# A change to a kernel

A Trainium2 kernel in raw Bass. Each change is traced through the code before it is run; then its result is given, and at the end why.

## The inputs

The reference program's inputs, by name, type and shape:

~~~text
x: float32 [64, 64, 1024]
itok_B_3_7: int32 [64]
itok_B_4_50: int32 [64]
L0_cond_A: float32 [8, 1024, 16]
L0_cond_B: float32 [8, 16, 1024]
L0_ffn_W_base: float32 [1024, 1024]
L0_ffn_b_base: float32 [1024]
L0_ffn_lora_A: float32 [16, 8, 1024]
L0_ffn_lora_B: float32 [16, 1024, 8]
L0_ffn_router_W: float32 [16, 1024]
L0_ffn_router_b: float32 [16]
L0_ffn_domain_prior: float32 [16]
L0_ffn_active: int32 [4]
L1_cond_A: float32 [64, 1024, 16]
L1_cond_B: float32 [64, 16, 1024]
L1_ffn_W: float32 [1024, 1024]
L1_ffn_b: float32 [1024]
L1_ffn_A: float32 [4, 8, 1024]
L1_ffn_Bm: float32 [4, 1024, 8]
L1_ffn_Wr: float32 [4, 1024]
~~~

## The kernel

This version passes the check below. Parts that the changes do not touch are left out, as marked.

~~~python
from contextlib import ExitStack
import concourse.bass as bass
from concourse import mybir
F32 = mybir.dt.float32
F32R = mybir.dt.float32r
BF16 = mybir.dt.bfloat16
I32 = mybir.dt.int32
ALU = mybir.AluOpType
ACT = mybir.ActivationFunctionType
AX = mybir.AxisListType
P = 128
D = 1024
KT = D // P
SEQS = 64
LEN = 64
RANK = 16
GROUP = 8
STEPS = SEQS // GROUP
TOK = GROUP * LEN
HALF = TOK // 2
HSEQ = GROUP // 2
HR_ = HSEQ * RANK
ADAPT0 = 8
EXP = 4
ER = 8
LR = EXP * ER
FC = EXP * (ER + 1)
HC = P + LR + 2
CH = 4
KC = KT // CH
TT = TOK // P
SLOT = KT * RANK
PACK = KT * (2 * ER + 1) + 2
SLOTS = 2 * CH
SPARE = SLOTS - 1
WRING = 3
WIDE = D + FC
WIDE_PARTS = ((slice(0, 384), 0), (slice(768, WIDE), 1), (slice(384, 768), 2))
F_PART = 1
F_AT = D - 768
QUARTERS = (2, 3, 0, 1)
EPS = 1e-12
# ... lines 43 to 46 left out
def two_layer_adapter_lora(nc, x_in, id0_row, all_ids, a0, b0_tab, ab1_tab, w0, w1, exp0, exp0_rows,
                           exp1_in, exp1_rows, bias, identity, marks, out):
    with ExitStack() as ctx:
        def sb(name, shape, dt=F32):
            return ctx.enter_context(nc.sbuf_tensor(name, shape, dt))
        def split(name, shape):
            return sb(name + "_hi", shape, F32R), sb(name + "_lo", shape, F32R)
        def sem(name):
            return ctx.enter_context(nc.semaphore(name))
        def bank(name):
            return ctx.enter_context(nc.psum_tensor(name, [P, 512], F32))
        xraw = [sb(f"xraw{i}", [P, KT, TOK]) for i in range(2)]
        slots = [t[:, KC * i:KC * (i + 1), :].rearrange("p k t -> p (k t)") for t in xraw for i in range(CH)]
        xs = split("xs", [P, KT, HALF])
        abraw = sb("abraw", [P, GROUP, 2, SLOT])
        b0raw = sb("b0raw", [P, GROUP, SLOT])
        bst = split("bst", [P, KT, 4, HR_])
        a1s = split("a1s", [P, KT, GROUP * RANK])
# ... lines 65 to 77 left out
        f0s = sb("f0s", [P, 2, FC], F32R)
        f1s = sb("f1s", [P, 2, 2, FC], F32R)
        lp = sb("lp", [P, TT * P + HR_])
        lg = sb("lg", [P, TT, EXP])
        mx = sb("mx", [P, TT])
        ex = sb("ex", [P, TT, EXP])
        rs = sb("rs", [P, 2, TT])
        ident = sb("ident", [P, P])
# ... lines 86 to 88 left out
        idi = sb("idi", [P, 2, STEPS], I32)
        idf = sb("idf", [P, 2, STEPS])
        ids = sb("ids", [1, 2 * SEQS + EXP], I32)
        cb = sb("cb", [P, 2, EXP])
        bia = sb("bia", [P, 2, KT])
        bsum = sb("bsum", [P, KT])
        hr_hi, hr_lo = hr[:, :, 0, :], hr[:, :, 1, :]
        exp1_hi, exp1_lo = (w[:, :, D:WIDE] for w in w1s)
        zs = hsb[:].rearrange("p a n -> p (a n)")[:, 0:TT * FC].rearrange("p (j e c) -> p j e c", j=TT, e=EXP)
        a0raw = m0f = rows_raw = slots[SPARE]
        w0raw = [slots[k] if k < SPARE else slots[CH - 1] for k in range(KT)]
        w1raw = [slots[CH + k % WRING] for k in range(KT)]
        exp0_raw = lp[:, 0:EXP * PACK].rearrange("p (e n) -> p e n", e=EXP)
        exp0_zl = exp0_raw[:, :, 0:KT * (ER + 1)].rearrange("p e (k c) -> p e k c", k=KT)
        exp0_cols = exp0_raw[:, :, KT * (ER + 1):PACK - 2].rearrange("p e (k r) -> p e k r", k=KT)
        exp0_routerb, exp0_prior = exp0_raw[:, :, PACK - 2], exp0_raw[:, :, PACK - 1]
        exp0s = tuple(t[:, 0:KT * FC].rearrange("p (k c) -> p k c", c=FC) for t in c0s)
        exp1_raw = cm[:, 0:KT * FC].rearrange("p (k c) -> p k c", c=FC)
        w0s = tuple(w[:, :, 0:D] for w in w1s)
        ps_p, ps_s, ps_z, ps_h, ps_t = (bank(n) for n in ("ps_p", "ps_s", "ps_z", "ps_h", "ps_t"))
        ps_d = [bank(f"ps_d{i}") for i in range(3)]
        ids_in, ident_in, marks_in, exp0_in, exp1_sem, rows_in, a0_in = (
            sem(n) for n in ("ids_in", "ident_in", "marks_in", "exp0_in", "exp1_in", "rows_in", "a0_in"))
        w0_in = [sem(f"w0_in{i}") for i in range(KT)]
        w1_in = [sem(f"w1_in{i}") for i in range(WRING)]
        x_in_sem = [sem(f"x_in{i}") for i in range(CH)]
        gathered = sem("gathered")
        stored = [sem(f"stored{i}") for i in range(CH)]
        init_done = sem("init_done")
        a0_hi, a0_lo, small_hi, small_lo, rows_hi, rows_lo = (
            sem(n) for n in ("a0_hi", "a0_lo", "small_hi", "small_lo", "rows_hi", "rows_lo"))
        w0_hi, w0_lo, w1_hi, w1_lo = (
            sem(n) for n in ("w0_hi", "w0_lo", "w1_hi", "w1_lo"))
        m0_done, m0_hi, m0_copy, m0_lo, m0t_done, m0t_hi, m0t_lo = (
            sem(n) for n in ("m0_done", "m0_hi", "m0_copy", "m0_lo", "m0t_done", "m0t_hi", "m0t_lo"))
        f0_done, f0_hi, f0_lo, bias_step, ln_done = (
            sem(n) for n in ("f0_done", "f0_hi", "f0_lo", "bias_step", "ln_done"))
        x_hi, x_lo, x_lo_dve, x_used = (sem(n) for n in ("x_hi", "x_lo", "x_lo_dve", "x_used"))
        b_hi, b_lo, a_hi, a_lo = (sem(n) for n in ("b_hi", "b_lo", "a_hi", "a_lo"))
# ... lines 128 to 138 left out
        def steps(eng, body, apart=1):
            body(0, 0, False)
            with eng.Fori(0, (STEPS - 1 - apart) // 2) as turn:
                for u in range(2):
                    body(2 * turn + (u + 1), (u + 1) % 2, False)
            for g in range(STEPS - apart, STEPS):
                body(g, g % 2, g == STEPS - 1)
        def b_quarter(tensor, q):
            return tensor[:, :, q, :].rearrange("p k (b r) -> p b k r", b=HSEQ)
        def b_raw(q):
            seqs = slice(0, HSEQ) if q >= 2 else slice(HSEQ, GROUP)
            raw = abraw[:, seqs, 0, :] if q in (1, 2) else b0raw[:, seqs, :]
            return raw.rearrange("p b (k r) -> p b k r", k=KT)
        a_raw = abraw[:, :, 1, :].rearrange("p b (k r) -> p b k r", k=KT)
        def after_step(eng, signal, count):
            if not (isinstance(count, int) and count == 0):
                eng.wait_ge(signal, count)
        @block.sync
        def _(sp):
            def load_x(g, par, i):
                sp.dma_start(xraw[par][:, KC * i:KC * (i + 1), :],
                             x_in[bass.ds(g, 1), :, KC * i:KC * (i + 1), :]
                             .rearrange("a p k t -> p (a k) t")).then_inc(x_in_sem[i], 16)
            def pick(g):
                return [(sp.value_load(ids[0:1, bass.ds(g * GROUP + b, 1)], min_val=0, max_val=ADAPT0 - 1),
                         sp.value_load(ids[0:1, bass.ds(g * GROUP + (SEQS + b), 1)],
                                       min_val=0, max_val=SEQS - 1)) for b in range(GROUP)]
            def gather(picks, seqs):
                for b in seqs:
                    n0, n1 = picks[b]
                    sp.dma_start(b0raw[:, b, :],
                                 b0_tab[bass.ds(n0, 1)].rearrange("a p n -> p (a n)")).then_inc(gathered, 16)
                    sp.dma_start(abraw[:, b, :, :].rearrange("p a n -> p (a n)"),
                                 ab1_tab[bass.ds(n1, 1)].rearrange("a p n -> p (a n)")).then_inc(gathered, 16)
            def expert(e):
                return sp.value_load(ids[0:1, 2 * SEQS + e:2 * SEQS + e + 1], min_val=0, max_val=15)
            sp.dma_start(ids[:], all_ids).then_inc(ids_in, 16)
            sp.dma_start(a0raw, a0).then_inc(a0_in, 16)
            for k in range(SPARE):
                sp.dma_start(w0raw[k], w0[k]).then_inc(w0_in[k], 16)
            sp.wait_ge(ids_in, 16)
            experts = [expert(e) for e in range(EXP)]
            for e, n in enumerate(experts):
                sp.dma_start(exp0_raw[:, e, :], exp0[bass.ds(n, 1)].rearrange("a p n -> p (a n)")
                             ).then_inc(exp0_in, 16)
            picks = pick(0)
            sp.wait_ge(w0_lo, CH)
            sp.dma_start(w0raw[SPARE], w0[SPARE]).then_inc(w0_in[SPARE], 16)
            sp.dma_start(ident[:], identity).then_inc(ident_in, 16)
            gather(picks, range(HSEQ))
            load_x(0, 0, 0)
            gather(picks, range(HSEQ, GROUP))
            load_x(0, 0, 1)
            sp.dma_start(exp1_raw.rearrange("p k c -> p (k c)"), exp1_in).then_inc(exp1_sem, 16)
            sp.dma_start(bia[:], bias).then_inc(exp1_sem, 16)
            load_x(0, 0, 2)
            sp.wait_ge(w0_lo, KT)
            load_x(0, 0, CH - 1)
            sp.dma_start(mark[:], marks).then_inc(marks_in, 16)
            sp.dma_start(idi[:], id0_row).then_inc(marks_in, 16)
            for k in range(KT):
                if k >= WRING:
                    sp.wait_ge(w1_lo, k - WRING + 1)
                sp.dma_start(w1raw[k], w1[k]).then_inc(w1_in[k % WRING], 16)
                if k == 4:
                    sp.wait_ge(m0t_done, 1)
                    for e, n in enumerate(experts):
                        r0 = E0ROWS[0].start + e * ER
                        sp.dma_start(rows_raw[r0:r0 + ER, :],
                                     exp0_rows[bass.ds(n, 1)].rearrange("a r o -> (a r) o")
                                     ).then_inc(rows_in, 16)
                    sp.dma_start(rows_raw[E1ROWS[0], :], exp1_rows).then_inc(rows_in, 16)
            picks = pick(1)
            sp.wait_ge(b_lo, 4)
            sp.wait_ge(a_lo, 1)
            gather(picks, range(GROUP))
            for i in range(CH):
                if i == 0:
                    sp.wait_ge(w1_lo, KT)
                if i == CH - 1:
                    sp.wait_ge(rows_lo, 2)
                load_x(1, 1, i)
            def body(g, par, last):
                ahead = not (isinstance(g, int) and g >= STEPS - 2)
# ... lines 223 to 236 left out
                if ahead:
                    sp.wait_ge(stored[CH - 1], 16 * g + 16)
                    load_x(g + 2, par, CH - 1)
            steps(sp, body, 3)
# ... lines 241 to 243 left out
        def _(pe):
            def product(acc, left, right, first=True, final=True):
                (lh, ll), (rh, rl) = left, right
                pe.matmul(acc, lh, rh, start=first, stop=False, skip_group_check=True)
                pe.matmul(acc, lh, rl, start=False, stop=False, skip_group_check=True)
                return pe.matmul(acc, ll, rh, start=False, stop=final, skip_group_check=True)
            def stacked(acc, high, low, right, first=True, final=True):
                n = right.shape[-1]
                pe.matmul(acc, high, right.rearrange("p a n -> p (a n)"), start=first, stop=False,
                          skip_group_check=True)
                return pe.matmul(acc[:, 0:n], low, right[:, 0, :], start=False, stop=final,
                                 skip_group_check=True)
            def part(pair, *index):
                return tuple(t[index] for t in pair)
            ALL = slice(None)
            def project(g, half):
                if half == 0:
                    pe.wait_ge(b_lo, 4 * g + 4)
                    after_step(pe, cm_done, g)
                for kc in range(CH):
                    first_step = isinstance(g, int) and g == 0
                    if half == 0 or first_step:
                        pe.wait_ge(x_lo, (CH * half if first_step else 6 * g + 2) + kc + 1)
                    elif kc % 2 == 0:
                        pe.wait_ge(x_lo, 6 * g + 6 + kc // 2 + 1)
                    else:
                        pe.wait_ge(x_lo_dve, 2 * g + (kc // 2 - 1))
                    for k in range(KC * kc, KC * (kc + 1)):
                        cols = tuple(t[:, k, 2 - 2 * half:4 - 2 * half, :].rearrange("p a n -> p (a n)")
                                     for t in bst)
                        mm = product(ps_p[:, half * HALF:(half + 1) * HALF], cols, part(xs, ALL, k, ALL),
                                     k == 0, k == KT - 1)
                    mm.then_inc(x_used, 1)
            pe.wait_ge(a0_lo, 1)
            for k in range(KT):
                pe.wait_ge(w0_lo, k + 1)
                for h in range(2):
                    mm = product(ps_d[h][:], part(a1s, ALL, k, ALL),
                                 tuple(w[:, k, h * 512:(h + 1) * 512] for w in w0s), k == 0, k == KT - 1)
            mm.then_inc(m0_done, 1)
            pe.wait_ge(small_lo, 1)
            for k in range(KT):
                mm = product(ps_z[:, 0:FC], part(a1s, ALL, k, ALL), part(exp0s, ALL, k, ALL),
                             k == 0, k == KT - 1)
            mm.then_inc(f0_done, 1)
            pe.wait_ge(m0_copy, 2)
            pe.wait_ge(ident_in, 16)
            for k in range(KT):
                to = ps_d[2] if k < KT // 2 else ps_t
                mm = pe.transpose(to[:, (k % 4) * P:(k % 4 + 1) * P], m0f[:, k * P:(k + 1) * P], ident[:])
            mm.then_inc(m0t_done, 1)
            project(0, 0)
            project(0, 1)
            pe.wait_ge(m0t_lo, 2)
            pe.wait_ge(small_lo, 4)
            pe.wait_ge(init_done, 2)
            def body(g, par, last):
                after_step(pe, h_sum, 2 * g)
                for k in range(KT):
                    high, low = (t[:, k, 1:3, :].rearrange("p a n -> p (a n)") for t in bst)
                    mm = stacked(ps_h[:, 0:2 * HC], high, low, hr[:, k, :, :],
                                 k == 0, k == KT - 1)
                mm.then_inc(h_done, 1)
                pe.wait_ge(sel_built, 2 * g + 2)
                pe.wait_ge(c0_lo, g + 1)
                after_step(pe, c1_done, g)
                for half in range(2):
                    cols = slice(half * HALF, (half + 1) * HALF)
                    pe.matmul(ps_s[:, cols], sel[:, half, :], c0s[0][:, cols], start=True, stop=False,
                              skip_group_check=True)
                    mm = pe.matmul(ps_s[:, cols], sel[:, half, :], c0s[1][:, cols], start=False, stop=True,
                                   skip_group_check=True)
                mm.then_inc(sel_done, 1)
                def wide(n):
                    cols, at = WIDE_PARTS[n]
                    for k in range(KT):
                        if isinstance(g, int) and g == 0 and n == 0:
                            pe.wait_ge(w1_lo, k + 1)
                        mm = product(ps_d[at][:, 0:cols.stop - cols.start], part(a1s, ALL, k, ALL),
                                     part(w1s, ALL, k, cols), k == 0, k == KT - 1)
                    mm.then_inc(m1_done, 1)
                def route(layer, coefs, weights):
                    for j in range(TT):
                        high, low = part(coefs, ALL, slice(j * P, (j + 1) * P))
                        mm = stacked(ps_z[:, j * 2 * FC:(j + 1) * 2 * FC], high, low,
                                     weights[:, j // 2, :, :] if layer else weights[:])
                    mm.then_inc(z_done, 1)
                def turn():
                    for j in range(TT):
                        at = j * P + (j // 2) * HR_
                        mm = pe.transpose(ps_t[:, j * P:(j + 1) * P], lp[:, at:at + P], ident[:])
                    mm.then_inc(t_done, 1)
                pe.wait_ge(a_lo, g + 1)
                after_step(pe, d_out, KT * g)
# ... lines 338 to 342 left out
                pe.wait_ge(k1_lo, g + 1)
                pe.wait_ge(f0_lo, 1)
                after_step(pe, l_done, 2 * g)
                route(0, k1, f0s)
# ... lines 347 to 353 left out
                for half in range(2):
                    cols = slice(half * HALF, (half + 1) * HALF)
                    mm = product(ps_s[:, cols], part(hls, ALL, half, ALL), part(k2, ALL, cols), False, True)
                mm.then_inc(q_done, 1)
                if not last:
                    project(g + 1, 0)
# ... lines 360 to 366 left out
                def from_layer0(m):
                    product(ps_d[m % 3][:], part(m0s, ALL, slice(m * P, (m + 1) * P)), part(k1, ALL, ALL),
                            True, False)
# ... lines 370 to 373 left out
                for m in range(KT):
# ... lines 375 to 377 left out
                    for half in range(2):
                        cols = slice(half * HALF, (half + 1) * HALF)
                        mm = product(ps_d[m % 3][:, cols], part(m1x, ALL, half, slice(m * P, (m + 1) * P)),
                                     part(k2, ALL, cols), False, True)
                    mm.then_inc(d_done, 1)
            steps(pe, body)
        @block.scalar
        def _(act):
            def copy(dst, src):
                return act.activation(dst, src, ACT.Copy)
            def split_x(g, par, half, chunks=range(CH)):
                n = 2 * g + half
                for i in chunks:
                    act.wait_ge(x_in_sem[i], 16 * g + 16)
                    if not (isinstance(n, int) and n == 0):
                        act.wait_ge(x_used, CH * n + (i + 1 - CH))
                    copy(xs[0][:, KC * i:KC * (i + 1), :],
                         xraw[par][:, KC * i:KC * (i + 1), half * HALF:(half + 1) * HALF]).then_inc(x_hi, 1)
            def split_b(g):
                act.wait_ge(gathered, 16 * 2 * GROUP * (g + 1))
                for q in QUARTERS:
                    copy(b_quarter(bst[0], q), b_raw(q)).then_inc(b_hi, 1)
            def split_a(g):
                act.wait_ge(gathered, 16 * 2 * GROUP * (g + 1))
                copy(a1s[0][:].rearrange("p k (b r) -> p b k r", b=GROUP), a_raw).then_inc(a_hi, 1)
            def c0_high(g):
                act.wait_ge(cm_done, g + 1)
                copy(c0s[0][:], cm[:]).then_inc(c0_hi, 1)
            act.wait_ge(a0_in, 16)
            copy(a1s[0][:].rearrange("p k n -> p (k n)"), a0raw).then_inc(a0_hi, 1)
            for k in range(KT):
                act.wait_ge(w0_in[k], 16)
                copy(w0s[0][:, k, :], w0raw[k]).then_inc(w0_hi, 1)
                if k == 6:
                    act.wait_ge(exp0_in, 16 * EXP)
                    copy(exp0s[0].rearrange("p k (e c) -> p e k c", e=EXP), exp0_zl).then_inc(small_hi, 1)
                    copy(hr_hi[:, :, P:P + LR].rearrange("p k (e r) -> p e k r", e=EXP), exp0_cols
                         ).then_inc(small_hi, 1)
            act.wait_ge(bias_step, 1)
            act.activation(cb[:, 1, :], cb[:, 0, :], ACT.Ln).then_inc(ln_done, 1)
            act.activation(ex[:, 0, :], cb[:, 0, :], ACT.Exp)
            act.wait_ge(m0_done, 1)
            act.wait_ge(a0_lo, 1)
            for h in range(2):
                copy(m0f[:, h * 512:(h + 1) * 512], ps_d[h][:]).then_inc(m0_copy, 1)
                copy(m0s[0][:, h * 512:(h + 1) * 512], ps_d[h][:]).then_inc(m0_hi, 1)
            act.wait_ge(f0_done, 1)
            copy(f0s[:, 0, :], ps_z[:, 0:FC]).then_inc(f0_hi, 1)
            split_b(0)
            act.wait_ge(m0t_done, 1)
            for h, src in enumerate((ps_d[2], ps_t)):
                copy(hr_hi[:, 4 * h:4 * h + 4, 0:P], src[:].rearrange("p (k n) -> p k n", n=P)
                     ).then_inc(m0t_hi, 1)
            split_x(0, 0, 0)
            act.wait_ge(exp1_sem, 32)
            copy(exp1_hi, exp1_raw).then_inc(small_hi, 1)
            copy(hr_hi[:, :, P + LR:P + LR + 1], bia[:, 0, :].rearrange("p (k a) -> p k a", a=1)
                 ).then_inc(small_hi, 1)
            split_a(0)
            for k in range(KT):
                act.wait_ge(w1_in[k % WRING], 16 * (k // WRING + 1))
                copy(w1s[0][:, k, 0:D], w1raw[k]).then_inc(w1_hi, 1)
                if k < CH:
                    split_x(0, 0, 1, [k])
                if k == 5:
                    c0_high(0)
            act.wait_ge(rows_in, 16 * (EXP + 1))
            for half in range(2):
                copy(m1x[0][L0ROWS[half], half, :], rows_raw[L0ROWS[0], :]).then_inc(rows_hi, 1)
            def body(g, par, last):
                act.wait_ge(h_sum, 2 * g + 2)
                copy(hsb[:, 1, HR_:HR_ + LR], hsb[:, 1, 0:LR]).then_inc(h_copied, 1)
                act.wait_ge(sel_done, g + 1)
                copy(k1[0][:], ps_s[:]).then_inc(k1_hi, 1)
                def wide_high(n):
                    cols, at = WIDE_PARTS[n]
                    width = min(cols.stop, D) - cols.start
                    act.wait_ge(m1_done, 3 * g + n + 1)
                    for half in range(2):
                        if n == F_PART:
                            copy(f1s[L1ROWS[half], half, 0, :], ps_d[at][L1ROWS[half], F_AT:F_AT + FC])
                        copy(m1x[0][L1ROWS[half], half, cols.start:cols.start + width],
                             ps_d[at][L1ROWS[half], 0:width]).then_inc(m1_hi, 1)
                def coef_high(layer):
                    act.wait_ge(t_done, 2 * g + layer + 1)
                    for half in range(2):
                        rows, cols = (E0ROWS, E1ROWS)[layer][half], slice(half * HALF, (half + 1) * HALF)
                        copy(k2[0][rows, cols], ps_t[rows, cols]).then_inc(l_hi, 1)
                def softmax_exp(layer):
                    act.wait_ge(sm_step, 9 * g + 4 * layer + 3)
                    act.activation(ex[:], lg[:], ACT.Exp).then_inc(exp_done, 1)
                wide_high(0)
                act.wait_ge(ht_done, g + 1)
                copy(hts[0][:], ps_t[:, 0:P]).then_inc(ht_hi, 1)
                for half in range(2):
                    rows = E0ROWS[half]
                    copy(hls[0][rows, half, :], ps_t[rows, P:2 * P]).then_inc(ht_hi, 1)
                softmax_exp(0)
                if not last:
                    split_b(g + 1)
                    split_x(g + 1, 1 - par, 0)
                wide_high(1)
                coef_high(0)
                wide_high(2)
                act.wait_ge(c1_done, g + 1)
                for half in range(2):
                    cols = slice(half * HALF, (half + 1) * HALF)
                    copy(k2[0][L1ROWS[half], cols], cm[L1ROWS[half], cols]).then_inc(c1_hi, 1)
                if not last:
                    split_x(g + 1, 1 - par, 1)
                softmax_exp(1)
# ... lines 489 to 491 left out
                if not last:
                    c0_high(g + 1)
            steps(act, body)
        @block.vector
        def _(dve):
            def low(dst, whole, high):
                return dve.tensor_tensor(dst, whole, high.bitcast(F32), ALU.subtract)
            def masked(g):
                dve.wait_ge(x_used, 2 * CH * (g + 1))
                dve.tensor_tensor(cm[:].rearrange("p (a t) -> p a t", a=2),
                                  ps_p[:].rearrange("p (a t) -> p a t", a=2), mask, ALU.mult).then_inc(cm_done, 1)
            def select(g):
                after_step(dve, sel_done, g)
                for half in range(2):
                    dve.tensor_scalar(sel[:, half, :], adapter_of, idf[:, half, bass.ds(g, 1)], None,
                                      ALU.is_equal).then_inc(sel_built, 1)
            def c0_low(g):
                dve.wait_ge(c0_hi, g + 1)
                low(c0s[1][:], cm[:], c0s[0][:]).then_inc(c0_lo, 1)
            def split_b(g):
                for n, q in enumerate(QUARTERS):
                    dve.wait_ge(b_hi, 4 * g + n + 1)
                    low(b_quarter(bst[1], q), b_raw(q), b_quarter(bst[0], q)).then_inc(b_lo, 1)
            def split_x_odd(g, par):
                for i in (1, 3):
                    dve.wait_ge(x_hi, 2 * CH * g + CH + i + 1)
                    low(xs[1][:, KC * i:KC * (i + 1), :], xraw[par][:, KC * i:KC * (i + 1), HALF:],
                        xs[0][:, KC * i:KC * (i + 1), :]).then_inc(x_lo_dve, 1)
            for t in (*hls, f1s, *k2):
                dve.memset(t[:].bitcast(F32), 0.0)
            dve.memset(hr[:, :, :, HC - 1:HC].bitcast(F32), 0.0)
            dve.memset(hsb[:, 1, :], 0.0).then_inc(init_done, 1)
            dve.wait_ge(a0_hi, 1)
            low(a1s[1][:].rearrange("p k n -> p (k n)"), a0raw, a1s[0][:].rearrange("p k n -> p (k n)")
                ).then_inc(a0_lo, 1)
            for k in range(KT):
                dve.wait_ge(w0_hi, k + 1)
                low(w0s[1][:, k, :], w0raw[k], w0s[0][:, k, :]).then_inc(w0_lo, 1)
                if k == 6:
                    dve.wait_ge(small_hi, 2)
                    low(exp0s[1].rearrange("p k (e c) -> p e k c", e=EXP), exp0_zl,
                        exp0s[0].rearrange("p k (e c) -> p e k c", e=EXP)).then_inc(small_lo, 1)
                    low(hr_lo[:, :, P:P + LR].rearrange("p k (e r) -> p e k r", e=EXP), exp0_cols,
                        hr_hi[:, :, P:P + LR].rearrange("p k (e r) -> p e k r", e=EXP)).then_inc(small_lo, 1)
                    dve.tensor_scalar(cb[:, 0, :], exp0_prior, EPS, None, ALU.add).then_inc(bias_step, 1)
            for h in range(2):
                dve.wait_ge(m0_hi, h + 1)
                low(m0s[1][:, h * 512:(h + 1) * 512], ps_d[h][:], m0s[0][:, h * 512:(h + 1) * 512]
                    ).then_inc(m0_lo, 1)
            dve.wait_ge(f0_hi, 1)
            low(f0s[:, 1, :], ps_z[:, 0:FC], f0s[:, 0, :]).then_inc(f0_lo, 1)
            split_b(0)
            for h, src in enumerate((ps_d[2], ps_t)):
                dve.wait_ge(m0t_hi, h + 1)
                low(hr_lo[:, 4 * h:4 * h + 4, 0:P], src[:].rearrange("p (k n) -> p k n", n=P),
                    hr_hi[:, 4 * h:4 * h + 4, 0:P]).then_inc(m0t_lo, 1)
            dve.wait_ge(small_hi, 4)
            low(exp1_lo, exp1_raw, exp1_hi).then_inc(small_lo, 1)
            low(hr_lo[:, :, P + LR:P + LR + 1], bia[:, 0, :].rearrange("p (k a) -> p k a", a=1),
                hr_hi[:, :, P + LR:P + LR + 1]).then_inc(small_lo, 1)
            dve.tensor_tensor(bsum[:], bia[:, 0, :], bia[:, 1, :], ALU.add).then_inc(bias_step, 1)
            dve.wait_ge(ln_done, 1)
            dve.tensor_tensor(cb[:, 0, :], cb[:, 1, :], exp0_routerb, ALU.add).then_inc(bias_step, 1)
            dve.wait_ge(bias_step, 3)
            dve.memset(lp[:], 0.0).then_inc(init_done, 1)
            dve.wait_ge(marks_in, 32)
            dve.tensor_copy(idf[:], idi[:]).then_inc(bias_step, 1)
            for k in range(KT):
                dve.wait_ge(w1_hi, k + 1)
                low(w1s[1][:, k, 0:D], w1raw[k], w1s[0][:, k, 0:D]).then_inc(w1_lo, 1)
                if k == 5:
                    dve.wait_ge(bias_step, 4)
                    masked(0)
                    select(0)
                    c0_low(0)
            dve.wait_ge(rows_hi, 2)
            for half in range(2):
                low(m1x[1][L0ROWS[half], half, :], rows_raw[L0ROWS[0], :], m1x[0][L0ROWS[0], 0, :]
                    ).then_inc(rows_lo, 1)
            dve.wait_ge(init_done, 2)
            def body(g, par, last):
                whole = hsb[:].rearrange("p a n -> p (a n)")
                dve.wait_ge(h_done, g + 1)
                for half in range(2):
                    dve.tensor_reduce(whole[L1ROWS[half], 0:HC],
                                      ps_h[L1ROWS[1 - half], 0:2 * HC].rearrange("p (a n) -> p n a", a=2),
                                      AX.X, ALU.add).then_inc(h_sum, 1)
                dve.wait_ge(k1_hi, g + 1)
                low(k1[1][:], ps_s[:], k1[0][:]).then_inc(k1_lo, 1)
                def wide_low(n):
                    cols, at = WIDE_PARTS[n]
                    width = min(cols.stop, D) - cols.start
                    to = slice(cols.start, cols.start + width)
                    for half in range(2):
                        dve.wait_ge(m1_hi, 6 * g + 2 * n + half + 1)
                        low(m1x[1][L1ROWS[half], half, to], ps_d[at][L1ROWS[half], 0:width],
                            m1x[0][L1ROWS[half], half, to]).then_inc(m1_lo, 1)
                        if n == F_PART:
                            low(f1s[L1ROWS[half], half, 1, :], ps_d[at][L1ROWS[half], F_AT:F_AT + FC],
                                f1s[L1ROWS[half], half, 0, :]).then_inc(f1_lo, 1)
                def coef_low(layer):
                    for half in range(2):
                        rows, cols = (E0ROWS, E1ROWS)[layer][half], slice(half * HALF, (half + 1) * HALF)
                        dve.wait_ge(l_hi, 4 * g + 2 * layer + half + 1)
                        low(k2[1][rows, cols], ps_t[rows, cols], k2[0][rows, cols]).then_inc(l_lo, 1)
                def softmax(layer):
                    at = 9 * g + (4 if layer else 0)
                    dve.wait_ge(z_done, 2 * g + layer + 1)
                    dve.tensor_reduce(zs, ps_z[:, 0:TT * 2 * FC].rearrange("p (j a e c) -> p j e c a", j=TT,
                                                                           a=2, e=EXP),
                                      AX.X, ALU.add).then_inc(z_sum, 1)
                    dve.wait_ge(z_sum, 2 * g + layer + 1)
                    logits = zs[:, :, :, ER]
                    if layer == 0:
                        dve.tensor_tensor(lg[:], logits, cb[:, 0:1, :].to_broadcast([P, TT, EXP]), ALU.add
                                          ).then_inc(sm_step, 1)
                        dve.wait_ge(sm_step, at + 1)
                        logits = lg[:]
                    dve.tensor_reduce(mx[:], logits, AX.X, ALU.max).then_inc(sm_step, 1)
                    dve.wait_ge(sm_step, at + 2)
                    dve.tensor_tensor(lg[:], logits,
                                      mx[:].rearrange("p (j a) -> p j a", a=1).to_broadcast([P, TT, EXP]),
                                      ALU.subtract).then_inc(sm_step, 1)
                    dve.wait_ge(exp_done, 2 * g + layer + 1)
                    dve.tensor_reduce(rs[:, 0, :], ex[:], AX.X, ALU.add).then_inc(sm_step, 1)
                    dve.wait_ge(sm_step, at + 4)
                    dve.reciprocal(rs[:, 1, :], rs[:, 0, :]).then_inc(sm_step, 1)
                    dve.wait_ge(sm_step, at + 5)
                    dve.scalar_tensor_tensor(out=lg[:], in0=ex[:], scalar=2.0,
                                             in1=rs[:, 1, :].rearrange("p (j a) -> p j a", a=1)
                                             .to_broadcast([P, TT, EXP]),
                                             op0=ALU.mult, op1=ALU.mult).then_inc(alpha_done, 1)
                    dve.wait_ge(alpha_done, 2 * g + layer + 1)
                    to = lp[:, HR_:HR_ + TT * P].rearrange("p (j e r) -> p j e r", j=TT, r=ER)[
                        :, :, layer * EXP:(layer + 1) * EXP, :]
                    dve.tensor_tensor(to, zs[:, :, :, 0:ER],
                                      lg[:].rearrange("p j (e a) -> p j e a", a=1)
                                      .to_broadcast([P, TT, EXP, ER]), ALU.mult).then_inc(l_done, 1)
                wide_low(0)
                dve.wait_ge(ht_hi, 3 * g + 3)
                low(hts[1][:], ps_t[:, 0:P], hts[0][:])
                for half in range(2):
                    rows = E0ROWS[half]
                    ins = low(hls[1][rows, half, :], ps_t[rows, P:2 * P], hls[0][rows, half, :])
                ins.then_inc(ht_lo, 1)
                softmax(0)
                if not last:
                    split_b(g + 1)
                wide_low(1)
                coef_low(0)
                dve.wait_ge(q_done, g + 1)
                q = ps_s[:].rearrange("p (a t) -> p a t", a=2)
                dve.scalar_tensor_tensor(out=q, in0=q, scalar=hb, in1=mask,
                                         op0=ALU.add, op1=ALU.mult).then_inc(qm_done, 1)
                dve.wait_ge(qm_done, g + 1)
                dve.tensor_tensor(cm[:], cm[:], ps_s[:], ALU.add).then_inc(c1_done, 1)
                for half in range(2):
                    cols = slice(half * HALF, (half + 1) * HALF)
                    dve.wait_ge(c1_hi, 2 * g + half + 1)
                    low(k2[1][L1ROWS[half], cols], cm[L1ROWS[half], cols], k2[0][L1ROWS[half], cols]
                        ).then_inc(c1_lo, 1)
                wide_low(2)
                if not last:
                    split_x_odd(g + 1, 1 - par)
# ... lines 656 to 659 left out
                for m in range(KT):
                    dve.wait_ge(d_done, KT * g + m + 1)
                    dve.scalar_tensor_tensor(out=xraw[par][:, m, :], in0=ps_d[m % 3][:],
                                             scalar=bsum[:, m:m + 1], in1=xraw[par][:, m, :],
                                             op0=ALU.add, op1=ALU.add).then_inc(d_out, 1)
                    if not last and m == 1:
                        select(g + 1)
# ... lines 667 to 670 left out
        def _(pool):
            def low(dst, whole, high):
                return pool.tensor_tensor(dst, whole, high.bitcast(F32), ALU.subtract)
            def split_x(g, par, half, chunks):
                for i in chunks:
                    pool.wait_ge(x_hi, 2 * CH * g + CH * half + i + 1)
                    low(xs[1][:, KC * i:KC * (i + 1), :],
                        xraw[par][:, KC * i:KC * (i + 1), half * HALF:(half + 1) * HALF],
                        xs[0][:, KC * i:KC * (i + 1), :]).then_inc(x_lo, 1)
            def split_a(g):
                pool.wait_ge(a_hi, g + 1)
                low(a1s[1][:].rearrange("p k (b r) -> p b k r", b=GROUP), a_raw,
                    a1s[0][:].rearrange("p k (b r) -> p b k r", b=GROUP)).then_inc(a_lo, 1)
            split_x(0, 0, 0, range(CH))
            split_a(0)
            split_x(0, 0, 1, range(CH))
            def body(g, par, last):
                if not last:
                    split_x(g + 1, 1 - par, 0, range(CH))
                    split_x(g + 1, 1 - par, 1, (0, 2))
                    split_a(g + 1)
            steps(pool, body)
def kernel(x, itok_B_3_7, itok_B_4_50, L0_cond_A, L0_cond_B, L0_ffn_W_base, L0_ffn_b_base, L0_ffn_lora_A,
# ... lines 694 to 698 left out
    x, id0, id1, A0, B0, W0, b0, EA, EB, RW, Rb, prior, active, A1, B1, W1, b1, LA, LB, WR = (
        np.asarray(a) for a in (
            x, itok_B_3_7, itok_B_4_50, L0_cond_A, L0_cond_B, L0_ffn_W_base, L0_ffn_b_base, L0_ffn_lora_A,
            L0_ffn_lora_B, L0_ffn_router_W, L0_ffn_router_b, L0_ffn_domain_prior, L0_ffn_active, L1_cond_A,
            L1_cond_B, L1_ffn_W, L1_ffn_b, L1_ffn_A, L1_ffn_Bm, L1_ffn_Wr))
    def tiles(a):
        return np.swapaxes(a.reshape(*a.shape[:-1], KT, P), -1, -2)
# ... lines 706 to 730 left out
        "exp1_in": tiles(np.concatenate([LA, WR[:, None, :]], axis=1)).transpose(2, 3, 0, 1).reshape(P, -1),
        "exp1_rows": LB.transpose(0, 2, 1).reshape(LR, D),
        "bias": tiles(np.stack([b0, b1])).transpose(1, 0, 2),
# ... lines 734 to 738 left out
    for name, a in named.items():
        a = np.ascontiguousarray(a)
        arrays[name] = a
        args.append(nc.dram_tensor(name, a.shape, mybir.dt.from_np(a.dtype), kind="ExternalInput").ap())
    out = nc.dram_tensor("out", (STEPS, P, KT, TOK), F32, kind="ExternalOutput").ap()
# ... lines 744 to 748 left out
~~~

## The check

Each version is built for the chip and then run in the instruction-level simulator with its race detector on. The run must end, and the outputs must be finite and agree with the reference within bounds. A version can fail by a data race, a semaphore race, a deadlock, NaN or inf, wrong values, a read of memory that it has not written, or a refusal by the build. The simulator fills memory that was never written with NaN and refuses most reads of bytes that still belong to an earlier tile. The race detector takes semaphore waits and drains, with what follows from them, as order. Queue order serves between TensorE's matmuls and transposes, except in the row-tile case below; on another engine it does not order a compute instruction's write after an earlier compute instruction's read, whatever the distance. It also counts as data races, when nothing orders them, two engines on one PSUM bank and 32-partition quadrant, reads included; two matmuls from different row tiles of one tiling mode into one bank and quadrant; and two Pool instructions in which different Q7 cores both read or both write the same 16 partitions, the cores being counted from each operand's start partition. A wait on an engine's compute instruction covers its earlier compute instructions. Most reads of SBUF or PSUM bytes last written under another tensor's name are refused, padding included.

## Change 1, to the kernel above

~~~diff
--- before.py
+++ after.py
@@ -95,8 +95,9 @@
         hr_hi, hr_lo = hr[:, :, 0, :], hr[:, :, 1, :]
         exp1_hi, exp1_lo = (w[:, :, D:WIDE] for w in w1s)
         zs = hsb[:].rearrange("p a n -> p (a n)")[:, 0:TT * FC].rearrange("p (j e c) -> p j e c", j=TT, e=EXP)
-        a0raw = m0f = rows_raw = slots[SPARE]
-        w0raw = [slots[k] if k < SPARE else slots[CH - 1] for k in range(KT)]
+        a0raw = b0raw[:].rearrange("p b n -> p (b n)")
+        w0raw = slots
+        m0f = rows_raw = slots[SPARE]
         w1raw = [slots[CH + k % WRING] for k in range(KT)]
         exp0_raw = lp[:, 0:EXP * PACK].rearrange("p (e n) -> p e n", e=EXP)
         exp0_zl = exp0_raw[:, :, 0:KT * (ER + 1)].rearrange("p e (k c) -> p e k c", k=KT)
@@ -104,6 +105,7 @@
         exp0_routerb, exp0_prior = exp0_raw[:, :, PACK - 2], exp0_raw[:, :, PACK - 1]
         exp0s = tuple(t[:, 0:KT * FC].rearrange("p (k c) -> p k c", c=FC) for t in c0s)
         exp1_raw = cm[:, 0:KT * FC].rearrange("p (k c) -> p k c", c=FC)
+        a0s = a1s
         w0s = tuple(w[:, :, 0:D] for w in w1s)
         ps_p, ps_s, ps_z, ps_h, ps_t = (bank(n) for n in ("ps_p", "ps_s", "ps_z", "ps_h", "ps_t"))
         ps_d = [bank(f"ps_d{i}") for i in range(3)]
@@ -159,10 +161,11 @@
                 sp.dma_start(xraw[par][:, KC * i:KC * (i + 1), :],
                              x_in[bass.ds(g, 1), :, KC * i:KC * (i + 1), :]
                              .rearrange("a p k t -> p (a k) t")).then_inc(x_in_sem[i], 16)
+            def values(first, count, limit):
+                return nc.values_load_multi_w_load_instructions(
+                    ids[0:1, bass.ds(first, count)], (mybir.EngineType.SP,), min_val=0, max_val=limit - 1)[1]
             def pick(g):
-                return [(sp.value_load(ids[0:1, bass.ds(g * GROUP + b, 1)], min_val=0, max_val=ADAPT0 - 1),
-                         sp.value_load(ids[0:1, bass.ds(g * GROUP + (SEQS + b), 1)],
-                                       min_val=0, max_val=SEQS - 1)) for b in range(GROUP)]
+                return tuple(zip(values(g * GROUP, GROUP, ADAPT0), values(g * GROUP + SEQS, GROUP, SEQS)))
             def gather(picks, seqs):
                 for b in seqs:
                     n0, n1 = picks[b]
@@ -170,36 +173,34 @@
                                  b0_tab[bass.ds(n0, 1)].rearrange("a p n -> p (a n)")).then_inc(gathered, 16)
                     sp.dma_start(abraw[:, b, :, :].rearrange("p a n -> p (a n)"),
                                  ab1_tab[bass.ds(n1, 1)].rearrange("a p n -> p (a n)")).then_inc(gathered, 16)
-            def expert(e):
-                return sp.value_load(ids[0:1, 2 * SEQS + e:2 * SEQS + e + 1], min_val=0, max_val=15)
             sp.dma_start(ids[:], all_ids).then_inc(ids_in, 16)
             sp.dma_start(a0raw, a0).then_inc(a0_in, 16)
-            for k in range(SPARE):
+            for k in range(KT):
                 sp.dma_start(w0raw[k], w0[k]).then_inc(w0_in[k], 16)
             sp.wait_ge(ids_in, 16)
-            experts = [expert(e) for e in range(EXP)]
-            for e, n in enumerate(experts):
-                sp.dma_start(exp0_raw[:, e, :], exp0[bass.ds(n, 1)].rearrange("a p n -> p (a n)")
-                             ).then_inc(exp0_in, 16)
             picks = pick(0)
-            sp.wait_ge(w0_lo, CH)
-            sp.dma_start(w0raw[SPARE], w0[SPARE]).then_inc(w0_in[SPARE], 16)
             sp.dma_start(ident[:], identity).then_inc(ident_in, 16)
-            gather(picks, range(HSEQ))
-            load_x(0, 0, 0)
-            gather(picks, range(HSEQ, GROUP))
-            load_x(0, 0, 1)
-            sp.dma_start(exp1_raw.rearrange("p k c -> p (k c)"), exp1_in).then_inc(exp1_sem, 16)
-            sp.dma_start(bia[:], bias).then_inc(exp1_sem, 16)
-            load_x(0, 0, 2)
-            sp.wait_ge(w0_lo, KT)
-            load_x(0, 0, CH - 1)
+            sp.wait_ge(a0_lo, 1)
+            for i in range(CH):
+                gather(picks, range(2 * i, 2 * i + 2))
+                sp.wait_ge(w0_lo, i + 1)
+                load_x(0, 0, i)
             sp.dma_start(mark[:], marks).then_inc(marks_in, 16)
             sp.dma_start(idi[:], id0_row).then_inc(marks_in, 16)
-            for k in range(KT):
-                if k >= WRING:
+            experts = values(2 * SEQS, EXP, 16)
+            for k in range(KT):
+                if k < WRING:
+                    sp.wait_ge(w0_lo, CH + k + 1)
+                else:
                     sp.wait_ge(w1_lo, k - WRING + 1)
                 sp.dma_start(w1raw[k], w1[k]).then_inc(w1_in[k % WRING], 16)
+                if k == 0:
+                    for e, n in enumerate(experts):
+                        sp.dma_start(exp0_raw[:, e, :], exp0[bass.ds(n, 1)].rearrange("a p n -> p (a n)")
+                                     ).then_inc(exp0_in, 16)
+                if k == 1:
+                    sp.dma_start(exp1_raw.rearrange("p k c -> p (k c)"), exp1_in).then_inc(exp1_sem, 16)
+                    sp.dma_start(bia[:], bias).then_inc(exp1_sem, 16)
                 if k == 4:
                     sp.wait_ge(m0t_done, 1)
                     for e, n in enumerate(experts):
@@ -278,14 +279,9 @@
             for k in range(KT):
                 pe.wait_ge(w0_lo, k + 1)
                 for h in range(2):
-                    mm = product(ps_d[h][:], part(a1s, ALL, k, ALL),
+                    mm = product(ps_d[h][:], part(a0s, ALL, k, ALL),
                                  tuple(w[:, k, h * 512:(h + 1) * 512] for w in w0s), k == 0, k == KT - 1)
             mm.then_inc(m0_done, 1)
-            pe.wait_ge(small_lo, 1)
-            for k in range(KT):
-                mm = product(ps_z[:, 0:FC], part(a1s, ALL, k, ALL), part(exp0s, ALL, k, ALL),
-                             k == 0, k == KT - 1)
-            mm.then_inc(f0_done, 1)
             pe.wait_ge(m0_copy, 2)
             pe.wait_ge(ident_in, 16)
             for k in range(KT):
@@ -293,6 +289,11 @@
                 mm = pe.transpose(to[:, (k % 4) * P:(k % 4 + 1) * P], m0f[:, k * P:(k + 1) * P], ident[:])
             mm.then_inc(m0t_done, 1)
             project(0, 0)
+            pe.wait_ge(small_lo, 1)
+            for k in range(KT):
+                mm = product(ps_z[:, 0:FC], part(a0s, ALL, k, ALL), part(exp0s, ALL, k, ALL),
+                             k == 0, k == KT - 1)
+            mm.then_inc(f0_done, 1)
             project(0, 1)
             pe.wait_ge(m0t_lo, 2)
             pe.wait_ge(small_lo, 4)
@@ -404,36 +405,35 @@
                 act.wait_ge(cm_done, g + 1)
                 copy(c0s[0][:], cm[:]).then_inc(c0_hi, 1)
             act.wait_ge(a0_in, 16)
-            copy(a1s[0][:].rearrange("p k n -> p (k n)"), a0raw).then_inc(a0_hi, 1)
+            copy(a0s[0][:].rearrange("p k n -> p (k n)"), a0raw).then_inc(a0_hi, 1)
             for k in range(KT):
                 act.wait_ge(w0_in[k], 16)
                 copy(w0s[0][:, k, :], w0raw[k]).then_inc(w0_hi, 1)
-                if k == 6:
-                    act.wait_ge(exp0_in, 16 * EXP)
-                    copy(exp0s[0].rearrange("p k (e c) -> p e k c", e=EXP), exp0_zl).then_inc(small_hi, 1)
-                    copy(hr_hi[:, :, P:P + LR].rearrange("p k (e r) -> p e k r", e=EXP), exp0_cols
-                         ).then_inc(small_hi, 1)
-            act.wait_ge(bias_step, 1)
-            act.activation(cb[:, 1, :], cb[:, 0, :], ACT.Ln).then_inc(ln_done, 1)
-            act.activation(ex[:, 0, :], cb[:, 0, :], ACT.Exp)
             act.wait_ge(m0_done, 1)
-            act.wait_ge(a0_lo, 1)
             for h in range(2):
                 copy(m0f[:, h * 512:(h + 1) * 512], ps_d[h][:]).then_inc(m0_copy, 1)
                 copy(m0s[0][:, h * 512:(h + 1) * 512], ps_d[h][:]).then_inc(m0_hi, 1)
-            act.wait_ge(f0_done, 1)
-            copy(f0s[:, 0, :], ps_z[:, 0:FC]).then_inc(f0_hi, 1)
-            split_b(0)
             act.wait_ge(m0t_done, 1)
             for h, src in enumerate((ps_d[2], ps_t)):
                 copy(hr_hi[:, 4 * h:4 * h + 4, 0:P], src[:].rearrange("p (k n) -> p k n", n=P)
                      ).then_inc(m0t_hi, 1)
+            split_b(0)
             split_x(0, 0, 0)
+            act.wait_ge(exp0_in, 16 * EXP)
+            copy(exp0s[0].rearrange("p k (e c) -> p e k c", e=EXP), exp0_zl).then_inc(small_hi, 1)
+            copy(hr_hi[:, :, P:P + LR].rearrange("p k (e r) -> p e k r", e=EXP), exp0_cols
+                 ).then_inc(small_hi, 1)
             act.wait_ge(exp1_sem, 32)
             copy(exp1_hi, exp1_raw).then_inc(small_hi, 1)
             copy(hr_hi[:, :, P + LR:P + LR + 1], bia[:, 0, :].rearrange("p (k a) -> p k a", a=1)
                  ).then_inc(small_hi, 1)
+            act.wait_ge(f0_done, 1)
+            copy(f0s[:, 0, :], ps_z[:, 0:FC]).then_inc(f0_hi, 1)
             split_a(0)
+            act.wait_ge(bias_step, 1)
+            act.activation(cb[:, 1, :], cb[:, 0, :], ACT.Ln).then_inc(ln_done, 1)
+            act.wait_ge(ln_done, 1)
+            act.activation(ex[:, 0, :], cb[:, 1, :], ACT.Exp)
             for k in range(KT):
                 act.wait_ge(w1_in[k % WRING], 16 * (k // WRING + 1))
                 copy(w1s[0][:, k, 0:D], w1raw[k]).then_inc(w1_hi, 1)
@@ -473,10 +473,10 @@
                     rows = E0ROWS[half]
                     copy(hls[0][rows, half, :], ps_t[rows, P:2 * P]).then_inc(ht_hi, 1)
                 softmax_exp(0)
+                wide_high(1)
                 if not last:
                     split_b(g + 1)
                     split_x(g + 1, 1 - par, 0)
-                wide_high(1)
                 coef_high(0)
                 wide_high(2)
                 act.wait_ge(c1_done, g + 1)
@@ -522,33 +522,32 @@
             dve.memset(hr[:, :, :, HC - 1:HC].bitcast(F32), 0.0)
             dve.memset(hsb[:, 1, :], 0.0).then_inc(init_done, 1)
             dve.wait_ge(a0_hi, 1)
-            low(a1s[1][:].rearrange("p k n -> p (k n)"), a0raw, a1s[0][:].rearrange("p k n -> p (k n)")
+            low(a0s[1][:].rearrange("p k n -> p (k n)"), a0raw, a0s[0][:].rearrange("p k n -> p (k n)")
                 ).then_inc(a0_lo, 1)
             for k in range(KT):
                 dve.wait_ge(w0_hi, k + 1)
                 low(w0s[1][:, k, :], w0raw[k], w0s[0][:, k, :]).then_inc(w0_lo, 1)
-                if k == 6:
-                    dve.wait_ge(small_hi, 2)
-                    low(exp0s[1].rearrange("p k (e c) -> p e k c", e=EXP), exp0_zl,
-                        exp0s[0].rearrange("p k (e c) -> p e k c", e=EXP)).then_inc(small_lo, 1)
-                    low(hr_lo[:, :, P:P + LR].rearrange("p k (e r) -> p e k r", e=EXP), exp0_cols,
-                        hr_hi[:, :, P:P + LR].rearrange("p k (e r) -> p e k r", e=EXP)).then_inc(small_lo, 1)
-                    dve.tensor_scalar(cb[:, 0, :], exp0_prior, EPS, None, ALU.add).then_inc(bias_step, 1)
             for h in range(2):
                 dve.wait_ge(m0_hi, h + 1)
                 low(m0s[1][:, h * 512:(h + 1) * 512], ps_d[h][:], m0s[0][:, h * 512:(h + 1) * 512]
                     ).then_inc(m0_lo, 1)
-            dve.wait_ge(f0_hi, 1)
-            low(f0s[:, 1, :], ps_z[:, 0:FC], f0s[:, 0, :]).then_inc(f0_lo, 1)
-            split_b(0)
             for h, src in enumerate((ps_d[2], ps_t)):
                 dve.wait_ge(m0t_hi, h + 1)
                 low(hr_lo[:, 4 * h:4 * h + 4, 0:P], src[:].rearrange("p (k n) -> p k n", n=P),
                     hr_hi[:, 4 * h:4 * h + 4, 0:P]).then_inc(m0t_lo, 1)
+            split_b(0)
+            dve.wait_ge(small_hi, 2)
+            low(exp0s[1].rearrange("p k (e c) -> p e k c", e=EXP), exp0_zl,
+                exp0s[0].rearrange("p k (e c) -> p e k c", e=EXP)).then_inc(small_lo, 1)
+            low(hr_lo[:, :, P:P + LR].rearrange("p k (e r) -> p e k r", e=EXP), exp0_cols,
+                hr_hi[:, :, P:P + LR].rearrange("p k (e r) -> p e k r", e=EXP)).then_inc(small_lo, 1)
+            dve.tensor_scalar(cb[:, 0, :], exp0_prior, EPS, None, ALU.add).then_inc(bias_step, 1)
             dve.wait_ge(small_hi, 4)
             low(exp1_lo, exp1_raw, exp1_hi).then_inc(small_lo, 1)
             low(hr_lo[:, :, P + LR:P + LR + 1], bia[:, 0, :].rearrange("p (k a) -> p k a", a=1),
                 hr_hi[:, :, P + LR:P + LR + 1]).then_inc(small_lo, 1)
+            dve.wait_ge(f0_hi, 1)
+            low(f0s[:, 1, :], ps_z[:, 0:FC], f0s[:, 0, :]).then_inc(f0_lo, 1)
             dve.tensor_tensor(bsum[:], bia[:, 0, :], bia[:, 1, :], ALU.add).then_inc(bias_step, 1)
             dve.wait_ge(ln_done, 1)
             dve.tensor_tensor(cb[:, 0, :], cb[:, 1, :], exp0_routerb, ALU.add).then_inc(bias_step, 1)
@@ -635,9 +634,9 @@
                     ins = low(hls[1][rows, half, :], ps_t[rows, P:2 * P], hls[0][rows, half, :])
                 ins.then_inc(ht_lo, 1)
                 softmax(0)
+                wide_low(1)
                 if not last:
                     split_b(g + 1)
-                wide_low(1)
                 coef_low(0)
                 dve.wait_ge(q_done, g + 1)
                 q = ps_s[:].rearrange("p (a t) -> p a t", a=2)
~~~

### Trace

1. The diff in order.
   - Names: `a0raw` moves from `slots[7]` to `b0raw`. `w0raw` becomes eight distinct slots. `m0f` and `rows_raw` keep `slots[7]`. `a0s` is another name for `a1s`.
   - SP: ids are loaded by `values`. All eight `w0` loads come first. The gathers wait on `a0_lo` and x chunk i waits on `w0_lo`. `exp0`, `exp1_in` and `bias` move into the w1 loop at k = 0 and 1.
   - PE: the `f0` product into `ps_z` moves behind `project(0, 0)`.
   - ACT prologue: the exp0 copies, `f0s` copy, `split_b(0)`, Ln and Exp move. Exp now reads `cb[:, 1, :]`.
   - ACT body: `wide_high(1)` moves before `split_b(g+1)` and `split_x`.
   - DVE prologue and body: the matching moves.

2. Shapes. `SLOT` = 8·16 = 128, so `b0raw` viewed flat is 8·128 = 1024 fp32 per partition. `a1s[0]` flat is 8·128 = 1024. A slot is KC·TOK = 2·512 = 1024, equal to one `w0[k]` row of D. Nothing is enlarged, and each view stays inside one tensor's name.

3. Does a gather overwrite `a0raw` while it is read? ACT copies it (`a0_hi`), and DVE subtracts after `wait_ge(a0_hi, 1)` and raises `a0_lo`. SP runs `sp.wait_ge(a0_lo, 1)` before the first `gather`. Both reads and the a0 load are therefore complete. `abraw` has no earlier user.

4. x over w0. For i = 0, `w0_lo >= 1` precedes the write of chunk 0, which is slot 0. For i = 3, `w0_lo >= 4` precedes slot 3. Each DVE low k follows `w0_hi` k+1, so both readers are covered. The w1 loads at k = 0, 1, 2 target slots 4, 5, 6 and wait for 5, 6, 7. At k = 3 slot 4 returns with `w1_lo >= 1`, and k = 7 uses slot 5 with `w1_lo >= 5`, whose last occupant was k = 4. These counts match.

5. Slot 7. `w0raw[7]` is read by ACT and by DVE, whose eighth `w0_lo` PE awaits before `m0_done`. ACT writes `m0f` only after `m0_done`. Its removed wait on `a0_lo` is implied by the same chain, since PE waits on `a0_lo` first. The rows DMA waits on `m0t_done`, after the transposes that read `m0f`. `load_x(1, 1, 3)` still waits on `rows_lo` 2.

6. Does `split_a(0)` overwrite `a0s` while the delayed f0 product reads it? ACT executes `act.wait_ge(f0_done, 1)` before `split_a(0)`, and Pool's low waits for `a_hi`. So nothing reaches `a1s` early. `w1s[:, :, 0:D]` is rewritten by ACT after `m0_done`, and by DVE after `w1_hi`.

7. `exp0s` lives in `c0s`. PE needs `small_lo >= 1`, raised after DVE's `small_hi >= 2`. `c0_high(0)` is issued after the `f0_done` wait, and `c0_low(0)` after `c0_hi`, so neither reaches the product's operands. `ps_z`: ACT reads after `f0_done`, DVE after `f0_hi`, and PE's next write (`route`) after `f0_lo`. No two engines meet in that bank, which matters because the Trainium skill's PSUM page makes such a meeting an error even for disjoint columns.

8. Prologue deadlock run.
   - SP reaches w1 k = 0, 1, 2 needing only `ids_in`, `a0_lo` and `w0_lo` up to 7. These come from loads it has already issued.
   - PE does m0, then the transposes. ACT does `m0t_hi`, `split_b(0)` (16 gathers, 256) and `split_x(0,0,0)`. DVE does `m0t_lo` and `b_lo` to 4. Pool takes `x_lo` to 4.
   - PE finishes `project(0, 0)`. ACT exp0 gives `small_hi` 2, DVE gives `small_lo` 2, and PE gives `f0_done`. In between ACT only needs `exp1_sem` 32, from loads issued at k = 1.
   - ACT gives `f0_hi`, then `a_hi`, then waits on `bias_step` 1. DVE raised it before waiting for `small_hi` 4. DVE's `ln_done` wait is answered by Ln. `marks_in` was issued before the w1 loop.
   - In the w1 loop ACT k = 0 to 3 wait on `x_used` 1 to 4, already there. Pool continues after `a_lo`, `project(0, 1)` reaches `x_used` 8, and DVE's `masked(0)` at k = 5 passes. ACT's `c0_high(0)` follows its sixth `w1_hi`, which DVE needed. SP at k = 4 has `m0t_done`.
   No cycle appears.

9. Ln and Exp. Could DVE's write of `cb[:, 0, :]` meet the late Exp read? DVE waits only for `ln_done` 1 before that write, and nothing covers Exp. Exp now reads `cb[:, 1, :]`, which DVE only reads, so the question goes away. `act.wait_ge(ln_done, 1)` also orders Ln's write before Exp's read; the Trainium skill's vector page warns that issue order alone leaves such a read stale. The input is ln(prior + 1e-12), so Exp is finite. `ex` is overwritten by softmax later, behind `sm_step`.

10. `lp` and `cm`. `lp` receives exp0, and is read by ACT (seen through `small_hi`) and by DVE for the two lows, prior and routerb. Its memset waits on `bias_step` 3, the routerb add, which covers DVE's earlier reads. `cm` receives exp1, ACT's read is under `small_hi` 4, and DVE's own read lies before the instruction that makes `bias_step` 4, awaited before `masked(0)`. The increments are tensor_scalar 1, bsum 2, cb 3, idf 4, as the waits need. `bia` is visible to DVE through `small_hi` 4.

11. Other PSUM banks. `ps_d[0]` and `ps_d[1]` are read by DVE before its `m0t_lo` pair, and PE's `m0t_lo >= 2` covers those reads before `wide`. `ps_d[2]` and `ps_t` are the two awaited sources themselves. `project(0, 0)` touches only `ps_p`.

12. Steady state: can `wide_high(1)` block `split_b(g+1)` for ever? It waits `m1_done` 3g+2. PE lines around `wide(1)` are left out. The old order put `wide_high(1)` before `coef_high(0)` and `wide_low(1)` before `coef_low(0)`; the q product uses k2's layer-0 rows, and `cm`'s c1 follows `q_done`. So in the passing code `wide(1)` had to finish without q, and `project(g + 1, 0)`, the printed consumer of `b_lo`, comes after `q_done`. For g = 0, 3 and 6 the moved split therefore arrives in time; at g = 7 `last` skips it. DVE's `m1_hi` 6g+4 comes from ACT with no new dependence.

13. Overwrites in the body. ACT's write of `bst` for g+1 still follows `h_sum` 2g+2, hence PE's reads. `split_x` keeps its `x_used` counts. `gather` waits in SP's body are partly left out, but a later `b_lo` only delays them.

14. `values` reads `ids` after `ids_in`: columns 8g to 8g+7, 64 onward, and 128 to 131, with limits 8, 64 and 16 as before. `zip` gives eight pairs, and experts are loaded after the gathers of `picks`. The helper's return form and register use are not shown, so the verdict does not rest on them.

15. Weighing: no fault is found. The riskiest new access is the gather into `b0raw` over a0, closed by `sp.wait_ge(a0_lo, 1)`; the second is `split_a(0)`, closed by `act.wait_ge(f0_done, 1)`. The remaining doubt is the helper and the omitted PE lines. The forecast is a pass.

Verdict before the run: it passes the check (chance of passing: 84 in 100).

### Result

The version passed the check.

## Why change 1 passed

A near version failed with a data race:

~~~text
RaceCondition: Single-core race (core 0)
WRITE(cb) without proper synchronization with prior op READ(cb) which is Activation instruction #31, but this WRITE is only synchronized with Activation instructions through #30.
Prior Instruction I-3138 : ACT Activation out=[dt.float32@ex_set:[[16, 128], [1, 4]]] in=[dt.float32@cb_set:[[8, 128], [1, 4]], 0, 1, 0] func=ActivationFunctionType.Exp 
Current Instruction I-3558 : DVE TensorTensor wait:S[ln_done]>=1 out=[dt.float32@cb_set:[[8, 128], [1, 4]]] in=[dt.float32@cb_set+4:[[8, 128], [1, 4]], dt.float32@lp_set+136:[[576, 128], [138, 4]]] op=AluOpType.add  update:S[bias_step]++1
~~~

From that version to this one:

~~~diff
--- before.py
+++ after.py
@@ -433,5 +433,6 @@
             act.wait_ge(bias_step, 1)
             act.activation(cb[:, 1, :], cb[:, 0, :], ACT.Ln).then_inc(ln_done, 1)
-            act.activation(ex[:, 0, :], cb[:, 0, :], ACT.Exp)
+            act.wait_ge(ln_done, 1)
+            act.activation(ex[:, 0, :], cb[:, 1, :], ACT.Exp)
             for k in range(KT):
                 act.wait_ge(w1_in[k % WRING], 16 * (k // WRING + 1))
~~~

The easiest place to break was the router bias setup. DVE overwrites `cb[:, 0, :]` after `dve.wait_ge(ln_done, 1)`, and `ln_done` is raised by Ln, one instruction before Exp. In the near version Exp still read `cb[:, 0, :]`. The message names that pair: Exp is Activation instruction #31, and the DVE add is synchronized only through #30.

In the kernel before the change Exp had the same operand, but stood ahead of the ACT copies that raise `small_hi` to 4. DVE's `dve.wait_ge(small_hi, 4)`, placed before the add, therefore covered Exp. Change 1 puts those copies, and the one that raises `f0_hi`, ahead of Exp, so DVE's earlier waits no longer reach it.

The passing line is `act.activation(ex[:, 0, :], cb[:, 1, :], ACT.Exp)`. DVE only reads `cb[:, 1, :]`, so no DVE write can meet this read. The added `act.wait_ge(ln_done, 1)` orders Ln's write of that half before Exp reads it.

The deciding rule comes from the check and the message: a wait on an engine's compute instruction covers that instruction and its earlier compute instructions, not the next. What the add's write would do to Exp on a chip is not run.

The trace in hindsight. The forecast was right. Step 9 decided it: it asked whether the `cb` write could meet the late Exp and closed this with the new operand and ACT's own wait.

One phrase there is false. "DVE waits only for `ln_done` 1 before that write" omits `small_hi` 4 and `f0_hi` 1, both awaited earlier by DVE; neither covers Exp in the new order, so the conclusion stands. Step 9 also did not say that DVE's earlier waits on ACT copies, `small_hi` 4 among them and `m0_hi` 1 the first, were the protection before the change. Step 15 ranked other accesses as riskier than this one.

Step 12 rested partly on PE lines left out, and steps 13 and 14 left SP's hidden waits and the `values` helper open. The pass settles these doubts for the build and simulator only.

To carry over. When prologue instructions are reordered across engines, recheck for every moved read which later-signalled instruction the overwriting engine waits on; a wait on the instruction just before the read does not cover the read.
